# A change to a kernel

A Trainium2 kernel in raw Bass for eight cores. Each change is traced through the code before it is run; then its result is given, and at the end why.

## The inputs

From the reference program:

~~~python
kernel_name = 'mk_adj_resnorm_d1_adj_r2_81babd'
_drawn_inputs = setup_inputs
def setup_inputs(seed: int=0):
    np.random.seed(seed)
    _w = jnp.asarray
    def _rec_inputs():
        import jax
        import jax.numpy as jnp
        _gk = jax.random.key(seed)
        x = -0.000929 + 1 * jax.random.normal(jax.random.fold_in(_gk, 1), (2048, 256), jnp.float32)
        _w = (1.0 + jnp.arange(2048, dtype=jnp.float32)) ** (-0.5)
        _w = _w / _w.mean()
        _pij = jnp.clip(0.0078125 * _w[:, None] * _w[None, :], 0.0, 1.0)
        _a = jax.random.uniform(jax.random.fold_in(_gk, 2), (2048, 2048)) < _pij
        _af = _a.astype(jnp.float32)
        _af = _af * jax.random.uniform(jax.random.fold_in(_gk, 3), (2048, 2048), jnp.float32, 0.05, 5.22011)
        adj = _af
        return (x, adj)
    x, adj = _rec_inputs()
    def _L0_gnn_setup():
        import jax, jax.numpy as jnp
        import numpy as np
        N = 1024
        HID = 256
        H = 8
        key = jax.random.key(seed)
        ks = jax.random.split(key, 8)
        x = jax.random.normal(ks[0], (N, HID), dtype=jnp.float32)
        sp = jax.random.normal(ks[1], (N, N), dtype=jnp.float32)
        zero_mask = jax.random.uniform(ks[2], (N, N)) < 0.2
        spatial_encoding = jnp.where(zero_mask, 0.0, sp)
        edge_encoding = jax.random.normal(ks[3], (N, N), dtype=jnp.float32)
        s = 1.0 / np.sqrt(HID)
        Wq = jax.random.normal(ks[4], (HID, HID * H), dtype=jnp.float32) * s
        Wk = jax.random.normal(ks[5], (HID, HID * H), dtype=jnp.float32) * s
        Wv = jax.random.normal(ks[6], (HID, HID * H), dtype=jnp.float32) * s
        Wout = jax.random.normal(ks[7], (HID * H, HID), dtype=jnp.float32) * (1.0 / np.sqrt(HID * H))
        return {'x': x, 'spatial_encoding': spatial_encoding, 'edge_encoding': edge_encoding, 'Wq': Wq, 'Wk': Wk, 'Wv': Wv, 'Wout': Wout}
    _L0_gnn_all = _L0_gnn_setup()
    _L0_gnn_in = {k: v for k, v in _L0_gnn_all.items() if k in ('Wq', 'Wk', 'Wv', 'Wout')}
    del _L0_gnn_all
    return {'x': x, 'adj': adj, 'L0_gnn_Wq': _L0_gnn_in['Wq'], 'L0_gnn_Wk': _L0_gnn_in['Wk'], 'L0_gnn_Wv': _L0_gnn_in['Wv'], 'L0_gnn_Wout': _L0_gnn_in['Wout']}
def setup_inputs(seed=0):
    import zlib
    import numpy as np
    out = dict(_drawn_inputs(seed))
    spreads = {}
    factors = {}
    for name, (base, spread) in spreads.items():
        noise = np.random.default_rng([zlib.crc32(name.encode()), seed]).standard_normal(out[name].shape)
        drawn = base * np.exp(spread * noise) if base else spread * noise
        out[name] = jnp.asarray(drawn.astype(out[name].dtype))
    for name, factor in factors.items():
        out[name] = (out[name] * factor).astype(out[name].dtype)
    return out
~~~

## The kernel

This version passes the check below. Parts that the changes do not touch are left out, as marked.

~~~python
from contextlib import ExitStack
import concourse.bass as bass
from concourse import mybir
F32 = mybir.dt.float32
F32R = mybir.dt.float32r
ALU = mybir.AluOpType
ACT = mybir.ActivationFunctionType
AX = mybir.AxisListType
CORES = 8
P = 128
BANK = 512
MASKED = -1000000.0
EPS = 1e-5
def build_program(n, d, H):
    nc = bass.Bass("TRN2", target_bir_lowering=False)
    R = n // H
    T = d // P
    ST = R // P
    CP = H // 2
    PAIRS = H // 2
    ITEMS = PAIRS * CP
    WIDE = ST * 2 * R
    HALF_SCALE = 0.5 * float(d) ** -0.5
    assert T == 2 and ST == 2 and 2 * R == BANK and 2 * d == BANK and H == CORES and CP == 4
    def dram(name, shape, kind="ExternalInput"):
        return nc.dram_tensor(name, shape, F32, kind=kind).ap()
# ... lines 27 to 30 left out
    x_t = dram("x_t", [PAIRS, P, T * 2 * R])
# ... lines 32 to 36 left out
    def sb(name, shape, dt=F32):
        return ctx.enter_context(nc.sbuf_tensor(name, shape, dt))
    def sem(name):
        return ctx.enter_context(nc.semaphore(name))
    LOGITS = 10
    m_hi, m_lo = sb("m_hi", [P, CP, T, BANK], F32R), sb("m_lo", [P, CP, T, BANK], F32R)
# ... lines 43 to 49 left out
    xa_hi, xa_lo = sb("xa_hi", [P, WIDE], F32R), sb("xa_lo", [P, WIDE], F32R)
    xb_hi, xb_lo = sb("xb_hi", [P, WIDE], F32R), sb("xb_lo", [P, WIDE], F32R)
    staging, wo_raw = sb("staging", [P, WIDE]), sb("wo_raw", [P, T, d])
# ... lines 53 to 65 left out
    wv_raw = logits[LOGITS - CP:]
    wk_hi, wk_lo = ([cut[:, :, :].rearrange("p k (t e) -> p k t e", t=T) for cut in cuts] for cuts in (p_hi, p_lo))
    masks = [wv_lo[:, c, :, :].rearrange("p t e -> p (t e)") for c in range(CP)]
    all_masked = p_sum[1]
    ps = ctx.enter_context(nc.psum_tensor("ps_ring", [P, 5, BANK], F32))
    ps_m = ctx.enter_context(nc.psum_tensor("ps_misc", [P, BANK], F32))
    ps_o = ctx.enter_context(nc.psum_tensor("ps_o", [P, 2, BANK], F32))
    wq_in, wk_in = [sem(f"wq_in{e}") for e in range(T)], [sem(f"wk_in{piece}") for piece in range(CP + 2)]
    adj_in, wv_in = [sem(f"adj_in{c}") for c in range(CP)], [sem(f"wv_in{c}") for c in range(CP)]
    xt_in, xn_in, wo_in, res_in = sem("xt_in"), sem("xn_in"), sem("wo_in"), sem("res_in")
    const_steps = sem("const_steps")
    wq_hi_ready, wq_lo_ready = sem("wq_hi_ready"), sem("wq_lo_ready")
    wk_hi_ready, wk_lo_ready = sem("wk_hi_ready"), sem("wk_lo_ready")
    filled, evicted = sem("filled"), sem("evicted")
    mk_hi_ready, q_hi_ready, z_hi_ready = sem("mk_hi_ready"), sem("q_hi_ready"), sem("z_hi_ready")
    wv_hi_ready, wv_lo_ready = sem("wv_hi_ready"), sem("wv_lo_ready")
    xt_hi_ready, xt_lo_ready = sem("xt_hi_ready"), sem("xt_lo_ready")
    xn_hi_ready, xn_lo_ready = sem("xn_hi_ready"), sem("xn_lo_ready")
    wo_hi_ready, wo_lo_ready = sem("wo_hi_ready"), sem("wo_lo_ready")
    mask_ready, bias_ready, masks_joined = sem("mask_ready"), sem("bias_ready"), sem("masks_joined")
    keep_ps, keep_ready = sem("keep_ps"), sem("keep_ready")
    max_steps = [sem(f"max_steps{h}") for h in range(2)]
    keymax_ps, rowmax_ready, maxes_ps, maxes_ready = (
        sem("keymax_ps"), sem("rowmax_ready"), sem("maxes_ps"), sem("maxes_ready"))
    shifted, last_shifted, exp_ready = sem("shifted"), sem("last_shifted"), sem("exp_ready")
# ... lines 91 to 95 left out
    y_ps, y_added = sem("y_ps"), sem("y_added")
    stats_ready, moments_ready, std_ready, rstd_ready, normed = (
        sem("stats_ready"), sem("moments_ready"), sem("std_ready"), sem("rstd_ready"), sem("normed"))
    stored = sem("stored")
    Z_LAG, O_LAG = CP, CP + 1
    LAST = PAIRS - 1
    BY_DVE = ITEMS - CP
    BY_POOL_TILES = 2 * BY_DVE
    STEPS = 2 * CP
    WARM_UPS = 8
    wk_pieces = [(0, slice(0, 1), slice(e, e + 1)) for e in range(T)] + [(0, slice(1, 2), slice(0, T))]
    wk_pieces += [(c, slice(0, 2), slice(0, T)) for c in range(1, CP)]
    def fill_numbers():
        order = [("m", 0, 0), ("m", 1, 0), ("q", 0, 0), ("m", 2, 0), ("q", 0, 1), ("m", 3, 0)]
        for r in range(1, CP + 1):
            order += [("q", r, 0), ("s", r - 1, 0), ("q", r, 1), ("s", r - 1, 1)]
        order += [("s", CP, 0), ("s", CP, 1), ("q", CP + 1, 0), ("q", CP + 1, 1), ("z", 0, 0), ("z", 0, 1)]
        order += [("s", CP + 1, 0), ("s", CP + 1, 1), ("z", 1, 0), ("z", 1, 1)]
        for g in range(CP + 2, ITEMS - 1):
            order += [("q", g, 0), ("q", g, 1), ("s", g, 0), ("s", g, 1), ("z", g - Z_LAG, 0), ("z", g - Z_LAG, 1)]
        g = ITEMS - 1
        order += [("q", g, 0), ("q", g, 1), ("s", g, 0), ("z", g - Z_LAG, 0), ("z", g - Z_LAG, 1), ("s", g, 1)]
        for i in range(BY_DVE, ITEMS):
            order += [("z", i, 0), ("z", i, 1)]
        return {name: at for at, name in enumerate(order)}
    FILLS = fill_numbers()
    def fill(kind, i, j=0):
        return FILLS[kind, i, j]
    def bank_of(f, half):
        return sorted((2 * f % 5, (2 * f + 1) % 5))[half]
    def half_of(f, half):
        return ps[:, bank_of(f, half), :]
    def parts_of(f):
        if bank_of(f, 1) == bank_of(f, 0) + 1:
            return [(slice(0, 2), slice(bank_of(f, 0), bank_of(f, 0) + 2))]
        return [(slice(half, half + 1), slice(bank_of(f, half), bank_of(f, half) + 1)) for half in range(2)]
    def halves_of(f):
        return (0, 1) if bank_of(f, 0) == 2 * f % 5 else (1, 0)
    def in_z_home(i):
        return i in (1, 3)
    def in_qk_home(i):
        return i in (ITEMS - 3, ITEMS - 1)
    def qk_of(i):
        return (z_hi, z_lo) if in_z_home(i) else (qk_hi, qk_lo)
    def z_of(i):
        return (qk_hi, qk_lo) if in_qk_home(i) else (z_hi, z_lo)
    def o_home(p):
        return (qk_hi, qk_lo) if p == LAST - 1 else (z_hi, z_lo)
    def o_cut(p, part):
        return o_home(p)[part][:, 0, :, :, :]
    def wo_cut(p, h, part):
        return o_home(p)[part][:, 1, 0, :, :] if h else (wo_hi, wo_lo)[part][:, :, :]
    def xt_of(p):
        return (xb_hi, xb_lo) if p else (xa_hi, xa_lo)
    def xt_cut(p, part):
        return xt_of(p)[part][:, :].rearrange("p (t q) -> p t q", t=T)
    def xn_cut(part):
        return (xa_hi, xa_lo)[part][:, :].rearrange("p (h s e) -> p h s e", h=2, s=ST)
    def tile_no(i, h):
        return 2 * i + h
    def logits_of(i, h):
        return logits[tile_no(i, h) % LOGITS]
    def sums_after(i):
        p, c = divmod(i, CP)
        return p * (2 * CP - 1) + 2 * c + 1
    def maxes_after(i):
        p, c = divmod(i, CP)
        return p * STEPS + 2 * c + (2 if c == CP - 1 else 1)
    def y_last(s, h):
        return ps[:, 2 * s + h, 0:d]
    block = ctx.enter_context(nc.Block())
    @block.sync
    def _(sp):
        def load_xt(p):
            sp.dma_start(staging[:, :], x_t[p]).then_inc(xt_in, 16)
        def load_xn(p):
            sp.dma_start(staging[:, :], x_n[p]).then_inc(xn_in, 16)
        def load_wv(c):
            sp.wait_ge(wk_lo_ready, c + 3)
            sp.dma_start(wv_raw[c][:, :], wv[c]).then_inc(wv_in[c], 16)
        def load_wo(h):
            if h:
                sp.wait_ge(wo_lo_ready, h)
            else:
                sp.wait_ge(wq_lo_ready, T)
            sp.dma_start(wo_raw[:, :, :], wout[h]).then_inc(wo_in, 16)
        def load_wk(piece):
            c, blocks, es = wk_pieces[piece]
            sp.dma_start(wk_raw[c][:, blocks, es], wk_t[c, :, blocks, es]).then_inc(wk_in[piece], 16)
        def load_adj(c):
            sp.dma_start(bias[:, c, :], adj_t[c]).then_inc(adj_in[c], 16)
        load_wk(0)
        load_wk(1)
        load_wk(2)
        load_wk(3)
        load_xt(0)
        load_wk(4)
        load_wk(5)
        for c in range(CP):
            load_adj(c)
        sp.wait_ge(xt_lo_ready, 1)
        load_xt(1)
        sp.dma_start(acc[:, :, :], x_res).then_inc(res_in, 16)
        load_wo(0)
        for c in range(CP):
            load_wv(c)
        sp.wait_ge(xt_lo_ready, 2)
        load_xn(0)
        load_wo(1)
        for p in range(1, PAIRS):
            sp.wait_ge(xn_lo_ready, p)
            if p + 1 < PAIRS:
                load_xt(p + 1)
                if p > 1:
                    load_wo(2 * p - 2)
                    load_wo(2 * p - 1)
                sp.wait_ge(xt_lo_ready, p + 2)
                load_xn(p)
            else:
                load_xn(p)
                for h in range(2 * p - 2, H):
                    load_wo(h)
        for s in range(ST):
            sp.wait_ge(normed, s + 1)
            sp.dma_start(out[:, s, :], acc[:, s, :]).then_inc(stored, 16)
        sp.wait_ge(stored, 16 * ST)
    @block.tensor
    def _(pe):
        def claim(f, second):
            if f - 2 + second > 0:
                pe.wait_ge(evicted, f - 2 + second)
        def warm_up():
            pe.wait_ge(const_steps, 2)
            for _ in range(WARM_UPS):
                pe.matmul(ps_m[:, 0:P], ident[:, :], ident[:, :], start=True, stop=True)
            pe.wait_ge(wk_in[0], 16)
            for _ in range(WARM_UPS // 4):
                pe.matmul(ps_m[:, 0:P], ident[:, :], ident[:, :], start=True, stop=True)
        def stage_m(c):
            f = fill("m", c)
            claim(f, 1)
            for blocks in (slice(0, 1), slice(1, 2)) if c == 0 else (slice(0, 2),):
                def landed(e):
                    return next(n + 1 for n, (pair, part, es) in enumerate(wk_pieces)
                                if pair == c and part == blocks and es.start <= e < es.stop)
                def m_of(t):
                    return half_of(f, t).rearrange("p (k e) -> p k e", k=2)[:, blocks]
                def product(t, a, b, e, **kw):
                    return pe.matmul(m_of(t), (wq_hi, wq_lo)[a][:, e, t * P:(t + 1) * P],
                                     (wk_hi, wk_lo)[b][c % 2][:, blocks, e, :], **kw)
                for e in range(T):
                    pe.wait_ge(wq_hi_ready, e + 1)
                    pe.wait_ge(wk_hi_ready, landed(e))
                    for t in range(T):
                        product(t, 0, 0, e, start=e == 0, stop=False)
                for e in range(T):
                    pe.wait_ge(wq_lo_ready, e + 1)
                    for t in range(T):
                        product(t, 1, 0, e, start=False, stop=False)
                for e in range(T):
                    pe.wait_ge(wk_lo_ready, landed(e))
                    for t in range(T):
                        done = product(t, 0, 1, e, start=False, stop=e == T - 1)
            done.then_inc(filled, 1)
        def stage_q_high(i, k):
            p, c = divmod(i, CP)
            f = fill("q", i, k)
            claim(f, 0)
            if p == 0:
                pe.wait_ge(evicted, fill("m", c) + 1)
            pe.wait_ge(xt_hi_ready, p + 1)
            for at, t in enumerate(halves_of(f)):
                if at:
                    claim(f, 1)
                for a in range(2):
                    for e in range(T):
                        pe.matmul(half_of(f, t), (m_hi, m_lo)[a][:, c, e, k * d + t * P:k * d + (t + 1) * P],
                                  xt_cut(p, 0)[:, e, :], start=a == e == 0, stop=False)
        def stage_q_low(i, k):
            p, c = divmod(i, CP)
            f = fill("q", i, k)
            pe.wait_ge(xt_lo_ready, p + 1)
            for t in halves_of(f):
                for e in range(T):
                    done = pe.matmul(half_of(f, t), m_hi[:, c, e, k * d + t * P:k * d + (t + 1) * P],
                                     xt_cut(p, 1)[:, e, :], start=False, stop=e == T - 1)
            done.then_inc(filled, 1)
        def stage_q(i, k):
            stage_q_high(i, k)
            stage_q_low(i, k)
        def s_product(i, h, s, a, b, e, **kw):
            p = i // CP
            return pe.matmul(half_of(fill("s", i, h), s), xt_cut(p, a)[:, e, h * R + s * P:h * R + (s + 1) * P],
                             qk_of(i)[b][:, h, e, :, :], **kw)
        def stage_s_high(i, h):
            f = fill("s", i, h)
            claim(f, 0)
            pe.wait_ge(q_hi_ready, 2 * i + 2)
            for at, s in enumerate(halves_of(f)):
                if at:
                    claim(f, 1)
                for a in range(2):
                    for e in range(T):
                        s_product(i, h, s, a, 0, e, start=a == e == 0, stop=False)
        def stage_s_low(i, h):
            pe.wait_ge(evicted, fill("q", i, 1) + 1)
            for s in halves_of(fill("s", i, h)):
                for e in range(T):
                    done = s_product(i, h, s, 0, 1, e, start=False, stop=e == T - 1)
            done.then_inc(filled, 1)
        def stage_s(i, h):
            stage_s_high(i, h)
            stage_s_low(i, h)
        def z_product(i, h, t, a, b, s, **kw):
            return pe.matmul(half_of(fill("z", i, h), t), xn_cut(a)[:, h, s, t * P:(t + 1) * P],
                             (p_hi, p_lo)[b][h][:, s, :], **kw)
# ... lines 312 to 323 left out
        def stage_z_low(i, h):
            pe.wait_ge(p_lo_ready, tile_no(i, h) + 1)
            for t in halves_of(fill("z", i, h)):
                for s in range(ST):
                    done = z_product(i, h, t, 0, 1, s, start=False, stop=s == ST - 1)
            done.then_inc(filled, 1)
        def stage_z(i, h):
            stage_z_high(i, h)
            stage_z_low(i, h)
        def o_product(i, k, t, a, b, e, **kw):
            c = i % CP
            return pe.matmul(ps_o[:, t, :], (wv_hi, wv_lo)[a][:, c, e, k * d + t * P:k * d + (t + 1) * P],
                             z_of(i)[b][:, e, k, :, :], **kw)
# ... lines 337 to 347 left out
        def stage_o_low(i, k):
            c = i % CP
            pe.wait_ge(evicted, fill("z", i, 1) + 1)
            for t in range(T):
                for e in range(T):
                    done = o_product(i, k, t, 0, 1, e, start=False, stop=c == CP - 1 and k == 1 and e == T - 1)
            done.then_inc(o_ps, 1)
        def stage_o(i, k):
            stage_o_high(i, k)
            stage_o_low(i, k)
# ... lines 358 to 385 left out
        def spread_maxes(p, h):
            pe.wait_ge(rowmax_ready, 2 * p + h + 1)
            for s in range(ST):
                done = pe.transpose(ps_m[:, h * R + s * P:h * R + (s + 1) * P],
                                    rowmax[:, h, s:s + 1].to_broadcast([P, P]), ident[:, :])
            done.then_inc(maxes_ps, 1)
        def count_masked():
            pe.wait_ge(masks_joined, 2 * CP - 1)
            pe.wait_ge(const_steps, 3)
            for s in range(ST):
                for k in range(2):
                    done = pe.matmul(ps_m[:, 2 * s:2 * s + 2], all_masked[:, k * R + s * P:k * R + (s + 1) * P],
                                     ones[:, :], start=k == 0, stop=k == 1)
            done.then_inc(keep_ps, 1)
        def sum_probs(p):
            pe.wait_ge(sums_joined, 2 * (p + 1))
            pe.wait_ge(maxes_ready, min(2 * p + 4, H))
            for h in range(2):
                for s in range(ST):
                    at = 2 * (ST * h + s)
                    done = pe.matmul(ps_m[:, at:at + 2], p_sum[h][:, s * P:(s + 1) * P], ones[:, :],
                                     start=True, stop=True)
            done.then_inc(denom_ps, 1)
        def y_product(p, h, y, s, e, a, b, **kw):
            return pe.matmul(y, o_cut(p, a)[:, e, h, s * P:(s + 1) * P], wo_cut(p, h, b)[:, e, :],
                             skip_group_check=True, **kw)
        def stage_y(p, h):
            pe.wait_ge(o_lo_ready, p + 1)
            pe.wait_ge(wo_lo_ready, 2 * p + h + 1)
            for s in range(ST):
                for e in range(T):
                    for a, b in ((0, 0), (0, 1), (1, 0)):
                        done = y_product(p, h, ps_o[:, h, s * d:(s + 1) * d], s, e, a, b,
                                         start=s == e == a == b == 0, stop=e == T - 1 and a == 1)
            done.then_inc(y_ps, 1)
        def last_y_product(s, h, e, a, b, **kw):
            return y_product(LAST, h, y_last(s, h), s, e, a, b, **kw)
        def stage_last_y():
            pe.wait_ge(wo_lo_ready, H)
            pe.wait_ge(evicted, fill("z", ITEMS - 1, 1) + 1)
            pe.wait_ge(o_hi_ready, LAST + 1)
            for h in range(2):
# ... lines 428 to 434 left out
            pe.wait_ge(o_hi_ready, LAST + 2)
            for h in range(2):
                for s in range(ST):
                    for b in range(2):
                        last_y_product(s, h, 1, 0, b, start=False, stop=False)
                    pe.wait_ge(o_lo_ready, LAST + 2)
                    last_y_product(s, h, 1, 1, 0, start=False, stop=True).then_inc(y_ps, 1)
        warm_up()
        stage_m(0)
        stage_m(1)
        stage_q(0, 0)
        stage_m(2)
        stage_q(0, 1)
        stage_m(3)
        for r in range(1, CP + 1):
            stage_q(r, 0)
            if r == CP:
                count_masked()
            stage_s(r - 1, 0)
            stage_q(r, 1)
            stage_s(r - 1, 1)
        transpose_keymax(0, 0)
        stage_s(CP, 0)
        spread_maxes(0, 0)
# ... lines 459 to 527 left out
    def _(act):
        def cut_wq(e):
            act.wait_ge(wq_in[e], 16)
            act.activation(wq_hi[:, e, :], wq_raw[:, e, :], ACT.Copy).then_inc(wq_hi_ready, 1)
        def cut_wk(piece):
            c, blocks, es = wk_pieces[piece]
            act.wait_ge(wk_in[piece], 16)
            if c >= 2:
                act.wait_ge(filled, fill("m", c - 2) + 1)
            act.activation(wk_hi[c % 2][:, blocks, es], wk_raw[c][:, blocks, es], ACT.Copy).then_inc(wk_hi_ready, 1)
        def cut_m(c):
            act.wait_ge(filled, fill("m", c) + 1)
            for half, banks in parts_of(fill("m", c)):
                done = act.activation(m_hi[:, c, half, :], ps[:, banks, :], ACT.Copy, scale=HALF_SCALE)
            done.then_inc(mk_hi_ready, 1)
        def cut_wv(c):
            act.wait_ge(wv_in[c], 16)
            act.activation(wv_hi[:, c, :, :].rearrange("p t e -> p (t e)"), wv_raw[c][:, :],
                           ACT.Copy).then_inc(wv_hi_ready, 1)
        def cut_xt(p):
            act.wait_ge(xt_in, 16 * (p + 1))
            if p > 1:
                act.wait_ge(filled, fill("s", p * CP - 1, 1) + 1)
            act.activation(xt_of(p)[0][:, :], staging[:, :], ACT.Copy).then_inc(xt_hi_ready, 1)
        def cut_xn(p):
            act.wait_ge(xn_in, 16 * (p + 1))
            if p:
                act.wait_ge(filled, fill("z", p * CP - 1, 1) + 1)
            else:
                act.wait_ge(filled, fill("s", CP - 1, 1) + 1)
            act.activation(xa_hi[:, :], staging[:, :], ACT.Copy).then_inc(xn_hi_ready, 1)
        def cut_wo(p, h):
            act.wait_ge(wo_in, 16 * (2 * p + h + 1))
            if h == 0 and p == 0:
                act.wait_ge(filled, fill("m", CP - 1) + 1)
            elif h == 0:
                act.wait_ge(y_ps, 2 * p - 1)
            elif p == LAST:
                act.wait_ge(o_ps, 2 * (ITEMS - 1))
            else:
                act.wait_ge(o_ps, 2 * CP * (p + 1))
                if p == LAST - 1:
                    act.wait_ge(filled, fill("s", ITEMS - 1, 1) + 1)
            act.activation(wo_cut(p, h, 0), wo_raw[:, :, :], ACT.Copy).then_inc(wo_hi_ready, 1)
        def cut_q(i, k):
            f = fill("q", i, k)
            act.wait_ge(filled, f + 1)
            if i >= 2:
                before = {2: 0, 3: 1, 4: 2, 5: 4}.get(i, i - 1)
                act.wait_ge(filled, fill("s", before, 1) + 1)
            for half, banks in parts_of(f):
                done = act.activation(qk_of(i)[0][:, :, half, k, :].rearrange("p h t r -> p t h r"),
                                      ps[:, banks, :].rearrange("p t (h r) -> p t h r", h=2), ACT.Copy)
            done.then_inc(q_hi_ready, 1)
        def copy_maxes(p, h):
            act.wait_ge(maxes_ps, 2 * p + h + 1)
            if p:
                act.wait_ge(shifted, tile_no(p * CP - 1, h) + 1)
            act.activation(maxes[h][:, :], ps_m[:, h * R:(h + 1) * R], ACT.Copy).then_inc(maxes_ready, 1)
        def exps(i, h):
            if tile_no(i, h) < BY_POOL_TILES:
                act.wait_ge(shifted, tile_no(i, h) + 1)
            else:
                act.wait_ge(last_shifted, tile_no(i, h) - BY_POOL_TILES + 1)
            act.activation(logits_of(i, h)[:, :], logits_of(i, h)[:, :], ACT.Exp, scale=2.0).then_inc(exp_ready, 1)
        def cut_p(i, h):
            act.wait_ge(exp_ready, tile_no(i, h) + 1)
            if i:
                act.wait_ge(filled, fill("z", i - 1, h) + 1)
            act.activation(p_hi[h][:, :, :].rearrange("p s e -> p (s e)"), logits_of(i, h)[:, :],
                           ACT.Copy).then_inc(p_hi_ready, 1)
        def cut_z(i, h):
            f = fill("z", i, h)
            act.wait_ge(filled, f + 1)
            if i > BY_DVE + 1:
                act.wait_ge(o_ps, 2 * (i - 1))
# ... lines 604 to 609 left out
        def cut_o(p):
            act.wait_ge(o_ps, 2 * CP * (p + 1))
            if p == LAST - 1:
                act.wait_ge(filled, fill("s", ITEMS - 1, 1) + 1)
            act.activation(o_cut(p, 0).rearrange("p t h r -> p t (h r)"), ps_o[:, :, :],
                           ACT.Copy).then_inc(o_hi_ready, 1)
        def cut_last_o(t):
            act.wait_ge(o_ps, 2 * (ITEMS - 1) + t + 1)
            act.activation(o_cut(LAST, 0)[:, t, :, :].rearrange("p h r -> p (h r)"), ps_o[:, t, :],
                           ACT.Copy).then_inc(o_hi_ready, 1)
        for e in range(T):
            act.dma_start(wq_raw[:, e, :], wq_t[:, e, :]).then_inc(wq_in[e], 16)
        act.wait_ge(const_steps, 3)
        act.activation(table_warm[:, :], ones[:, :], ACT.Exp)
        cut_wk(0)
        cut_wq(0)
        cut_wk(1)
        cut_wq(1)
        cut_wk(2)
        cut_wk(3)
        cut_xt(0)
        cut_m(0)
        cut_wk(4)
        cut_m(1)
        cut_q(0, 0)
        cut_wk(5)
        cut_m(2)
        cut_q(0, 1)
        cut_m(3)
        cut_wo(0, 0)
        for r in range(1, CP + 1):
            cut_q(r, 0)
            if r == 1:
                cut_xt(1)
            elif r < CP:
                cut_wv(2 * (r - 2))
            cut_q(r, 1)
            if 1 < r < CP:
                cut_wv(2 * (r - 2) + 1)
        copy_maxes(0, 0)
        cut_xn(0)
        exps(0, 0)
        cut_p(0, 0)
        copy_maxes(0, 1)
        cut_q(CP + 1, 0)
        exps(0, 1)
        cut_p(0, 1)
# ... lines 657 to 724 left out
        cut_z(ITEMS - 1, 1)
        cut_wo(LAST, 1)
        for t in range(T):
            cut_last_o(t)
        act.wait_ge(moments_ready, ST)
        act.activation(std[:, :], moments[:, :, 1], ACT.Sqrt, bias=eps[:, :]).then_inc(std_ready, 1)
    @block.gpsimd
    def _(pool):
        def cut_xt(p):
            pool.wait_ge(xt_hi_ready, p + 1)
            if p > 1:
                pool.wait_ge(max_steps[1], maxes_after(p * CP - 1))
            pool.tensor_tensor(xt_of(p)[1][:, :], staging[:, :], xt_of(p)[0][:, :],
                               ALU.subtract).then_inc(xt_lo_ready, 1)
        def cut_xn(p):
            pool.wait_ge(xn_hi_ready, p + 1)
            pool.tensor_tensor(xa_lo[:, :], staging[:, :], xa_hi[:, :], ALU.subtract).then_inc(xn_lo_ready, 1)
        def cut_wo(p, h):
            pool.wait_ge(wo_hi_ready, 2 * p + h + 1)
            pool.tensor_tensor(wo_cut(p, h, 1), wo_raw[:, :, :], wo_cut(p, h, 0),
                               ALU.subtract).then_inc(wo_lo_ready, 1)
        def cut_wv(c):
            pool.wait_ge(max_steps[c % 2], maxes_after(1 + c // 2))
            pool.wait_ge(masks_joined, 2 * CP - 1)
            pool.wait_ge(bias_ready, c + 1)
            pool.wait_ge(wv_hi_ready, c + 1)
            pool.tensor_tensor(wv_lo[:, c, :, :].rearrange("p t e -> p (t e)"), wv_raw[c][:, :],
                               wv_hi[:, c, :, :].rearrange("p t e -> p (t e)"),
                               ALU.subtract).then_inc(wv_lo_ready, 1)
        def make_mask(c):
            pool.wait_ge(adj_in[c], 16)
            pool.tensor_scalar(masks[c], bias[:, c, :], 0.0, None, ALU.is_equal).then_inc(mask_ready, 1)
        def join_masks(c):
            pool.wait_ge(mask_ready, c + 1)
            if c == 0:
                pool.tensor_tensor(all_masked[:, :], masks[c][:, 0:BANK], masks[c][:, BANK:WIDE],
                                   ALU.mult).then_inc(masks_joined, 1)
            else:
                for s in range(ST):
                    pool.wait_ge(masks_joined, 2 * c - 1 + s)
                    pool.tensor_tensor(all_masked[:, :], all_masked[:, :], masks[c][:, s * BANK:(s + 1) * BANK],
                                       ALU.mult).then_inc(masks_joined, 1)
        def shift(i, h):
            pool.wait_ge(maxes_ready, 2 * (i // CP) + h + 1)
            if h == 0 and i > 1 and i % CP:
                pool.wait_ge(max_steps[1], maxes_after(i + Z_LAG - 1))
            tile = logits_of(i, h)[:, :].rearrange("p (k q) -> p k q", q=R)
            pool.tensor_tensor(tile, tile, maxes[h][:, :].unsqueeze(1).to_broadcast([P, WIDE // R, R]),
                               ALU.subtract).then_inc(shifted, 1)
        def sum_probs(i, h):
            p, c = divmod(i, CP)
            total, prob = p_sum[h], logits_of(i, h)
            pool.wait_ge(exp_ready, tile_no(i, h) + 1)
            if c == 0:
                if p:
                    pool.wait_ge(denom_ps, p)
                else:
                    pool.wait_ge(keep_ps, 1)
                pool.tensor_tensor(total[:, :], prob[:, 0:BANK], prob[:, BANK:WIDE], ALU.add).then_inc(summed[h], 1)
            else:
                pool.wait_ge(summed[h], sums_after(i - 1))
                pool.tensor_tensor(total[:, :], total[:, :], prob[:, 0:BANK], ALU.add).then_inc(summed[h], 1)
                pool.wait_ge(summed[h], sums_after(i) - 1)
                pool.tensor_tensor(total[:, :], total[:, :], prob[:, BANK:WIDE], ALU.add).then_inc(summed[h], 1)
        pool.memset(ident[:, :], 0.0).then_inc(const_steps, 1)
        pool.wait_ge(const_steps, 1)
        pool.affine_select(out=ident[:, :], in_=ident[:, :], compare_op=ALU.not_equal, fill=1.0, base=0,
                           pattern=[[-1, P]], channel_multiplier=1).then_inc(const_steps, 1)
        pool.memset(eps[:, :], EPS)
        pool.memset(ones[:, :], 1.0).then_inc(const_steps, 1)
        cut_xt(0)
        for c in range(CP):
            make_mask(c)
        cut_wo(0, 0)
        cut_xt(1)
        for c in range(CP):
            join_masks(c)
        for c in range(CP):
            cut_wv(c)
        shift(0, 0)
# ... lines 805 to 837 left out
    def _(dve):
        def cut_wq(e):
            dve.wait_ge(wq_hi_ready, e + 1)
            dve.tensor_tensor(wq_lo[:, e, :], wq_raw[:, e, :], wq_hi[:, e, :], ALU.subtract).then_inc(wq_lo_ready, 1)
        def cut_wk(piece):
            c, blocks, es = wk_pieces[piece]
            dve.wait_ge(wk_hi_ready, piece + 1)
            dve.tensor_tensor(wk_lo[c % 2][:, blocks, es], wk_raw[c][:, blocks, es], wk_hi[c % 2][:, blocks, es],
                              ALU.subtract).then_inc(wk_lo_ready, 1)
        def cut_m(c):
            dve.wait_ge(mk_hi_ready, c + 1)
            for half, banks in parts_of(fill("m", c)):
                done = dve.scalar_tensor_tensor(m_lo[:, c, half, :], ps[:, banks, :], HALF_SCALE, m_hi[:, c, half, :],
                                                ALU.mult, ALU.subtract)
            done.then_inc(evicted, 1)
        def make_bias(c):
            dve.wait_ge(mask_ready, c + 1)
            dve.scalar_tensor_tensor(bias[:, c, :], masks[c], 0.5 * MASKED, bias[:, c, :],
                                     ALU.mult, ALU.add).then_inc(bias_ready, 1)
        def make_keep():
            dve.wait_ge(keep_ps, 1)
            dve.tensor_scalar(keep[:, :], ps_m[:, 0:2 * ST].rearrange("p (s o) -> p s o", o=2)[:, :, 0],
                              2 * P - 0.5, None, ALU.is_lt).then_inc(keep_ready, 1)
        def cut_q(i, k):
            dve.wait_ge(q_hi_ready, 2 * i + k + 1)
            for half, banks in parts_of(fill("q", i, k)):
                hi, lo = (cut[:, :, half, k, :].rearrange("p h t r -> p t h r") for cut in qk_of(i))
                done = dve.tensor_tensor(lo, ps[:, banks, :].rearrange("p t (h r) -> p t h r", h=2), hi, ALU.subtract)
            done.then_inc(evicted, 1)
        def add_bias(i, h):
            c = i % CP
            f = fill("s", i, h)
            dve.wait_ge(filled, f + 1)
            dve.wait_ge(bias_ready, c + 1)
            old = tile_no(i, h) - LOGITS
            if old >= 0:
                dve.wait_ge(summed[h], sums_after(old // 2))
                dve.wait_ge(p_lo_ready, old + 1)
            elif old >= -CP:
                dve.wait_ge(wv_lo_ready, old + CP + 1)
            new, offset = (raw.rearrange("p (s q) -> p s q", s=ST) for raw in (logits_of(i, h)[:, :], bias[:, c, :]))
            for half, banks in parts_of(f):
                done = dve.tensor_tensor(new[:, half, :], ps[:, banks, :], offset[:, half, :], ALU.add)
            done.then_inc(evicted, 1)
        def join_maxes(i, h):
            p, c = divmod(i, CP)
            new, key = logits_of(i, h), keymax[h]
            dve.wait_ge(evicted, fill("s", i, h) + 1)
            if c == 0:
                if p:
                    dve.wait_ge(keymax_ps, 2 * (p - 1) + h + 1)
                dve.tensor_tensor(key[:, :], new[:, 0:BANK], new[:, BANK:WIDE], ALU.max).then_inc(max_steps[h], 1)
            else:
                for s in range(ST):
                    dve.wait_ge(max_steps[h], p * STEPS + 2 * c - 1 + s)
                    dve.tensor_tensor(key[:, :], key[:, :], new[:, s * BANK:(s + 1) * BANK],
                                      ALU.max).then_inc(max_steps[h], 1)
            if c == CP - 1:
                dve.wait_ge(max_steps[h], (p + 1) * STEPS - 1)
                dve.tensor_tensor(key[:, 0:R], key[:, 0:R], key[:, R:BANK], ALU.max).then_inc(max_steps[h], 1)
        def reduce_maxes(p, h):
            dve.wait_ge(keymax_ps, 2 * p + h + 1)
            if h:
                dve.wait_ge(maxes_ready, 2 * p + 1)
            dve.tensor_reduce(rowmax[:, h, :], ps_m[:, h * R:(h + 1) * R].rearrange("p (s k) -> p s k", s=ST), AX.X,
                              ALU.max).then_inc(rowmax_ready, 1)
        def shift(i, h):
            dve.wait_ge(maxes_ready, 2 * (i // CP) + h + 1)
            tile = logits_of(i, h)[:, :].rearrange("p (k q) -> p k q", q=R)
            dve.tensor_tensor(tile, tile, maxes[h][:, :].unsqueeze(1).to_broadcast([P, WIDE // R, R]),
                              ALU.subtract).then_inc(last_shifted, 1)
        def cut_p(i, h):
            dve.wait_ge(p_hi_ready, tile_no(i, h) + 1)
            dve.tensor_tensor(p_lo[h][:, :, :].rearrange("p s e -> p (s e)"), logits_of(i, h)[:, :],
                              p_hi[h][:, :, :].rearrange("p s e -> p (s e)"),
                              ALU.subtract).then_inc(p_lo_ready, 1)
        def cut_z(i, h):
            dve.wait_ge(z_hi_ready, 2 * i + h + 1)
            for half, banks in parts_of(fill("z", i, h)):
                hi, lo = (cut[:, half, :, h, :] for cut in z_of(i))
                done = dve.tensor_tensor(lo, ps[:, banks, :].rearrange("p t (k r) -> p t k r", k=2), hi, ALU.subtract)
            done.then_inc(evicted, 1)
        def cut_o(p):
            dve.wait_ge(o_hi_ready, p + 1)
            hi, lo = (o_cut(p, part).rearrange("p t h r -> p t (h r)") for part in range(2))
            dve.tensor_tensor(lo, ps_o[:, :, :], hi, ALU.subtract).then_inc(o_lo_ready, 1)
        def cut_last_o(t):
            dve.wait_ge(o_hi_ready, LAST + t + 1)
            hi, lo = (o_cut(LAST, part)[:, t, :, :].rearrange("p h r -> p (h r)") for part in range(2))
            dve.tensor_tensor(lo, ps_o[:, t, :], hi, ALU.subtract).then_inc(o_lo_ready, 1)
        def sum_probs(i, h):
            total, prob = p_sum[h], logits_of(i, h)
            dve.wait_ge(exp_ready, tile_no(i, h) + 1)
            dve.wait_ge(summed[h], sums_after(i - 1))
            dve.tensor_tensor(total[:, :], total[:, :], prob[:, 0:BANK], ALU.add).then_inc(summed[h], 1)
            dve.wait_ge(summed[h], sums_after(i) - 1)
            dve.tensor_tensor(total[:, :], total[:, :], prob[:, BANK:WIDE], ALU.add).then_inc(summed[h], 1)
        def join_sums(p):
            for h in range(2):
                total = p_sum[h]
                dve.wait_ge(summed[h], sums_after(CP * p + CP - 1))
                dve.tensor_tensor(total[:, 0:R], total[:, 0:R], total[:, R:BANK], ALU.add).then_inc(sums_joined, 1)
        def invert_sums(p):
            dve.wait_ge(denom_ps, p + 1)
            if p:
                dve.wait_ge(weight_ready, p)
            dve.reciprocal(rdenom[:, :, :].rearrange("p h s -> p (h s)"),
                           ps_m[:, 0:4 * ST].rearrange("p (s o) -> p s o", o=2)[:, :, 0]).then_inc(rdenom_ready, 1)
        def make_weights(p):
            dve.wait_ge(rdenom_ready, p + 1)
            if p:
                dve.wait_ge(y_added, 2 * ST * p)
            dve.tensor_tensor(weight[:, :, :], rdenom[:, :, :], keep[:, :].unsqueeze(1).to_broadcast([P, 2, ST]),
                              ALU.mult).then_inc(weight_ready, 1)
        def add_head(p, h):
            for s in range(ST):
# ... lines 954 to 959 left out
                dve.scalar_tensor_tensor(acc[:, s, :], ps_o[:, h, s * d:(s + 1) * d], weight[:, h, s:s + 1],
                                         acc[:, s, :], ALU.mult, ALU.add).then_inc(y_added, 1)
        def add_last(s, h):
            done = 2 * ST * LAST
            dve.wait_ge(y_ps, 2 * LAST + 2 * h + s + 1)
            dve.wait_ge(weight_ready, LAST + 1)
            dve.wait_ge(y_added, done + s + 1 if h else done)
            dve.scalar_tensor_tensor(acc[:, s, :], y_last(s, h), weight[:, h, s:s + 1],
                                     acc[:, s, :], ALU.mult, ALU.add).then_inc(y_added, 1)
        def normalise():
            for h in range(2):
# ... lines 971 to 980 left out
            dve.wait_ge(rstd_ready, 1)
            for s in range(ST):
                dve.tensor_scalar(acc[:, s, :], acc[:, s, :], moments[:, s, 0:1], rstd[:, s:s + 1],
                                  ALU.subtract, ALU.mult).then_inc(normed, 1)
        cut_wq(0)
        cut_wk(0)
        cut_wq(1)
        cut_wk(1)
        cut_wk(2)
        cut_wk(3)
        cut_m(0)
        cut_wk(4)
        cut_m(1)
        cut_q(0, 0)
        cut_wk(5)
        cut_m(2)
        make_bias(0)
        cut_q(0, 1)
        make_bias(1)
        cut_m(3)
        for r in range(1, CP + 1):
            cut_q(r, 0)
            add_bias(r - 1, 0)
            join_maxes(r - 1, 0)
            if r == 1:
                make_bias(2)
            if r == CP:
                make_keep()
            cut_q(r, 1)
            add_bias(r - 1, 1)
            if r == CP:
                reduce_maxes(0, 0)
            join_maxes(r - 1, 1)
            if r == 1:
                make_bias(3)
        add_bias(CP, 0)
        reduce_maxes(0, 1)
        add_bias(CP, 1)
        cut_p(0, 0)
        cut_q(CP + 1, 0)
        cut_q(CP + 1, 1)
        cut_p(0, 1)
        cut_z(0, 0)
        join_maxes(CP, 0)
# ... lines 1025 to 1108 left out
def kernel(x, adj, L0_gnn_Wq, L0_gnn_Wk, L0_gnn_Wv, L0_gnn_Wout):
# ... lines 1110 to 1113 left out
    H = wq.shape[1] // d
    R, T, CP, ST, PAIRS = n // H, d // P, H // 2, n // H // P, H // 2
# ... lines 1116 to 1137 left out
~~~

## The check

Each version is built for the chip and then run in the instruction-level simulator with its race detector on. The run must end, and the outputs must be finite and agree with the reference within bounds. A version can fail by a data race, a semaphore race, a deadlock, NaN or inf, wrong values, a read of memory that it has not written, or a refusal by the build. The simulator fills memory that was never written with NaN and refuses most reads of bytes that still belong to an earlier tile. The race detector takes semaphore waits and drains, with what follows from them, as order. Queue order serves between TensorE's matmuls and transposes, except in the row-tile case below; on another engine it does not order a compute instruction's write after an earlier compute instruction's read, whatever the distance. It also counts as data races, when nothing orders them, two engines on one PSUM bank and 32-partition quadrant, reads included; two matmuls from different row tiles of one tiling mode into one bank and quadrant; and two Pool instructions in which different Q7 cores both read or both write the same 16 partitions, the cores being counted from each operand's start partition. A wait on an engine's compute instruction covers its earlier compute instructions. Most reads of SBUF or PSUM bytes last written under another tensor's name are refused, padding included.

## Change 1, to the kernel above

~~~diff
--- before.py
+++ after.py
@@ -72,12 +72,15 @@
     ps_o = ctx.enter_context(nc.psum_tensor("ps_o", [P, 2, BANK], F32))
     wq_in, wk_in = [sem(f"wq_in{e}") for e in range(T)], [sem(f"wk_in{piece}") for piece in range(CP + 2)]
     adj_in, wv_in = [sem(f"adj_in{c}") for c in range(CP)], [sem(f"wv_in{c}") for c in range(CP)]
+    first_xt_in = [sem(f"first_xt_in{e}") for e in range(T)]
     xt_in, xn_in, wo_in, res_in = sem("xt_in"), sem("xn_in"), sem("wo_in"), sem("res_in")
     const_steps = sem("const_steps")
     wq_hi_ready, wq_lo_ready = sem("wq_hi_ready"), sem("wq_lo_ready")
     wk_hi_ready, wk_lo_ready = sem("wk_hi_ready"), sem("wk_lo_ready")
     filled, evicted = sem("filled"), sem("evicted")
     mk_hi_ready, q_hi_ready, z_hi_ready = sem("mk_hi_ready"), sem("q_hi_ready"), sem("z_hi_ready")
+    second_filled, block_hi_ready, second_lo_ready = sem("second_filled"), sem("block_hi_ready"), sem("second_lo_ready")
+    first_xt_hi, first_xt_lo = sem("first_xt_hi"), sem("first_xt_lo")
     wv_hi_ready, wv_lo_ready = sem("wv_hi_ready"), sem("wv_lo_ready")
     xt_hi_ready, xt_lo_ready = sem("xt_hi_ready"), sem("xt_lo_ready")
     xn_hi_ready, xn_lo_ready = sem("xn_hi_ready"), sem("xn_lo_ready")
@@ -102,12 +105,13 @@
     BY_DVE = ITEMS - CP
     BY_POOL_TILES = 2 * BY_DVE
     STEPS = 2 * CP
-    WARM_UPS = 8
+    WARM_UPS = 10
     wk_pieces = [(0, slice(0, 1), slice(e, e + 1)) for e in range(T)] + [(0, slice(1, 2), slice(0, T))]
     wk_pieces += [(c, slice(0, 2), slice(0, T)) for c in range(1, CP)]
     def fill_numbers():
-        order = [("m", 0, 0), ("m", 1, 0), ("q", 0, 0), ("m", 2, 0), ("q", 0, 1), ("m", 3, 0)]
-        for r in range(1, CP + 1):
+        order = [("m", 0, 0), ("q", 0, 0), ("q", 0, 1), ("m", 1, 0), ("m", 2, 0)]
+        order += [("q", 1, 0), ("m", 3, 0), ("s", 0, 0), ("q", 1, 1), ("s", 0, 1)]
+        for r in range(2, CP + 1):
             order += [("q", r, 0), ("s", r - 1, 0), ("q", r, 1), ("s", r - 1, 1)]
         order += [("s", CP, 0), ("s", CP, 1), ("q", CP + 1, 0), ("q", CP + 1, 1), ("z", 0, 0), ("z", 0, 1)]
         order += [("s", CP + 1, 0), ("s", CP + 1, 1), ("z", 1, 0), ("z", 1, 1)]
@@ -161,11 +165,16 @@
     def maxes_after(i):
         p, c = divmod(i, CP)
         return p * STEPS + 2 * c + (2 if c == CP - 1 else 1)
+    def first_m(k):
+        return ps_o[:, :, :] if k else ps[:, bank_of(0, 0):bank_of(0, 1) + 1, :]
     def y_last(s, h):
         return ps[:, 2 * s + h, 0:d]
     block = ctx.enter_context(nc.Block())
     @block.sync
     def _(sp):
+        def load_first_xt(e):
+            half = slice(e * BANK, (e + 1) * BANK)
+            sp.dma_start(staging[:, half], x_t[0][:, half]).then_inc(first_xt_in[e], 16)
         def load_xt(p):
             sp.dma_start(staging[:, :], x_t[p]).then_inc(xt_in, 16)
         def load_xn(p):
@@ -187,19 +196,20 @@
         load_wk(0)
         load_wk(1)
         load_wk(2)
+        for e in range(T):
+            load_first_xt(e)
         load_wk(3)
-        load_xt(0)
         load_wk(4)
         load_wk(5)
         for c in range(CP):
             load_adj(c)
-        sp.wait_ge(xt_lo_ready, 1)
+        sp.wait_ge(first_xt_lo, T)
         load_xt(1)
         sp.dma_start(acc[:, :, :], x_res).then_inc(res_in, 16)
         load_wo(0)
         for c in range(CP):
             load_wv(c)
-        sp.wait_ge(xt_lo_ready, 2)
+        sp.wait_ge(xt_lo_ready, 1)
         load_xn(0)
         load_wo(1)
         for p in range(1, PAIRS):
@@ -209,7 +219,7 @@
                 if p > 1:
                     load_wo(2 * p - 2)
                     load_wo(2 * p - 1)
-                sp.wait_ge(xt_lo_ready, p + 2)
+                sp.wait_ge(xt_lo_ready, p + 1)
                 load_xn(p)
             else:
                 load_xn(p)
@@ -229,7 +239,7 @@
             for _ in range(WARM_UPS):
                 pe.matmul(ps_m[:, 0:P], ident[:, :], ident[:, :], start=True, stop=True)
             pe.wait_ge(wk_in[0], 16)
-            for _ in range(WARM_UPS // 4):
+            for _ in range(WARM_UPS // 5):
                 pe.matmul(ps_m[:, 0:P], ident[:, :], ident[:, :], start=True, stop=True)
         def stage_m(c):
             f = fill("m", c)
@@ -239,7 +249,8 @@
                     return next(n + 1 for n, (pair, part, es) in enumerate(wk_pieces)
                                 if pair == c and part == blocks and es.start <= e < es.stop)
                 def m_of(t):
-                    return half_of(f, t).rearrange("p (k e) -> p k e", k=2)[:, blocks]
+                    bank = ps_o[:, t, :] if blocks == slice(1, 2) else half_of(f, t)
+                    return bank.rearrange("p (k e) -> p k e", k=2)[:, blocks]
                 def product(t, a, b, e, **kw):
                     return pe.matmul(m_of(t), (wq_hi, wq_lo)[a][:, e, t * P:(t + 1) * P],
                                      (wk_hi, wk_lo)[b][c % 2][:, blocks, e, :], **kw)
@@ -256,14 +267,30 @@
                     pe.wait_ge(wk_lo_ready, landed(e))
                     for t in range(T):
                         done = product(t, 0, 1, e, start=False, stop=e == T - 1)
-            done.then_inc(filled, 1)
+                if blocks == slice(1, 2):
+                    done.then_inc(second_filled, 1)
+                else:
+                    done.then_inc(filled, 1)
+        def stage_first_q_high():
+            f = fill("q", 0, 0)
+            pe.wait_ge(evicted, fill("m", 0) + 1)
+            for e in range(T):
+                pe.wait_ge(first_xt_hi, e + 1)
+                for t in halves_of(f):
+                    for a in range(2):
+                        pe.matmul(half_of(f, t), (m_hi, m_lo)[a][:, 0, e, t * P:(t + 1) * P],
+                                  xt_cut(0, 0)[:, e, :], start=a == e == 0, stop=False)
         def stage_q_high(i, k):
             p, c = divmod(i, CP)
             f = fill("q", i, k)
             claim(f, 0)
             if p == 0:
                 pe.wait_ge(evicted, fill("m", c) + 1)
-            pe.wait_ge(xt_hi_ready, p + 1)
+                if c == 0:
+                    pe.wait_ge(second_lo_ready, 1)
+                pe.wait_ge(first_xt_hi, T)
+            else:
+                pe.wait_ge(xt_hi_ready, p)
             for at, t in enumerate(halves_of(f)):
                 if at:
                     claim(f, 1)
@@ -274,7 +301,10 @@
         def stage_q_low(i, k):
             p, c = divmod(i, CP)
             f = fill("q", i, k)
-            pe.wait_ge(xt_lo_ready, p + 1)
+            if p == 0:
+                pe.wait_ge(first_xt_lo, T)
+            else:
+                pe.wait_ge(xt_lo_ready, p)
             for t in halves_of(f):
                 for e in range(T):
                     done = pe.matmul(half_of(f, t), m_hi[:, c, e, k * d + t * P:k * d + (t + 1) * P],
@@ -441,12 +471,17 @@
                     last_y_product(s, h, 1, 1, 0, start=False, stop=True).then_inc(y_ps, 1)
         warm_up()
         stage_m(0)
+        stage_first_q_high()
+        stage_q_low(0, 0)
+        stage_q(0, 1)
         stage_m(1)
-        stage_q(0, 0)
         stage_m(2)
-        stage_q(0, 1)
+        stage_q(1, 0)
         stage_m(3)
-        for r in range(1, CP + 1):
+        stage_s(0, 0)
+        stage_q(1, 1)
+        stage_s(0, 1)
+        for r in range(2, CP + 1):
             stage_q(r, 0)
             if r == CP:
                 count_masked()
@@ -534,7 +569,16 @@
             act.wait_ge(wk_in[piece], 16)
             if c >= 2:
                 act.wait_ge(filled, fill("m", c - 2) + 1)
+                act.wait_ge(second_filled, 1)
             act.activation(wk_hi[c % 2][:, blocks, es], wk_raw[c][:, blocks, es], ACT.Copy).then_inc(wk_hi_ready, 1)
+        def cut_first_m(k):
+            cols = slice(k * d, (k + 1) * d)
+            if k:
+                act.wait_ge(second_filled, 1)
+            else:
+                act.wait_ge(filled, fill("m", 0) + 1)
+            act.activation(m_hi[:, 0, :, cols], first_m(k)[:, :, cols], ACT.Copy,
+                           scale=HALF_SCALE).then_inc(block_hi_ready, 1)
         def cut_m(c):
             act.wait_ge(filled, fill("m", c) + 1)
             for half, banks in parts_of(fill("m", c)):
@@ -544,8 +588,12 @@
             act.wait_ge(wv_in[c], 16)
             act.activation(wv_hi[:, c, :, :].rearrange("p t e -> p (t e)"), wv_raw[c][:, :],
                            ACT.Copy).then_inc(wv_hi_ready, 1)
+        def cut_first_xt(e):
+            half = slice(e * BANK, (e + 1) * BANK)
+            act.wait_ge(first_xt_in[e], 16)
+            act.activation(xa_hi[:, half], staging[:, half], ACT.Copy).then_inc(first_xt_hi, 1)
         def cut_xt(p):
-            act.wait_ge(xt_in, 16 * (p + 1))
+            act.wait_ge(xt_in, 16 * p)
             if p > 1:
                 act.wait_ge(filled, fill("s", p * CP - 1, 1) + 1)
             act.activation(xt_of(p)[0][:, :], staging[:, :], ACT.Copy).then_inc(xt_hi_ready, 1)
@@ -626,25 +674,28 @@
         cut_wk(1)
         cut_wq(1)
         cut_wk(2)
+        cut_first_m(0)
+        for e in range(T):
+            cut_first_xt(e)
+        cut_first_m(1)
         cut_wk(3)
-        cut_xt(0)
-        cut_m(0)
+        cut_q(0, 0)
         cut_wk(4)
+        cut_q(0, 1)
         cut_m(1)
-        cut_q(0, 0)
         cut_wk(5)
         cut_m(2)
-        cut_q(0, 1)
+        cut_q(1, 0)
         cut_m(3)
         cut_wo(0, 0)
-        for r in range(1, CP + 1):
+        cut_xt(1)
+        cut_q(1, 1)
+        for r in range(2, CP + 1):
             cut_q(r, 0)
-            if r == 1:
-                cut_xt(1)
-            elif r < CP:
+            if r < CP:
                 cut_wv(2 * (r - 2))
             cut_q(r, 1)
-            if 1 < r < CP:
+            if r < CP:
                 cut_wv(2 * (r - 2) + 1)
         copy_maxes(0, 0)
         cut_xn(0)
@@ -731,7 +782,7 @@
     @block.gpsimd
     def _(pool):
         def cut_xt(p):
-            pool.wait_ge(xt_hi_ready, p + 1)
+            pool.wait_ge(xt_hi_ready, p)
             if p > 1:
                 pool.wait_ge(max_steps[1], maxes_after(p * CP - 1))
             pool.tensor_tensor(xt_of(p)[1][:, :], staging[:, :], xt_of(p)[0][:, :],
@@ -792,7 +843,6 @@
                            pattern=[[-1, P]], channel_multiplier=1).then_inc(const_steps, 1)
         pool.memset(eps[:, :], EPS)
         pool.memset(ones[:, :], 1.0).then_inc(const_steps, 1)
-        cut_xt(0)
         for c in range(CP):
             make_mask(c)
         cut_wo(0, 0)
@@ -844,8 +894,17 @@
             dve.wait_ge(wk_hi_ready, piece + 1)
             dve.tensor_tensor(wk_lo[c % 2][:, blocks, es], wk_raw[c][:, blocks, es], wk_hi[c % 2][:, blocks, es],
                               ALU.subtract).then_inc(wk_lo_ready, 1)
+        def cut_first_m(k):
+            cols = slice(k * d, (k + 1) * d)
+            dve.wait_ge(block_hi_ready, k + 1)
+            dve.scalar_tensor_tensor(m_lo[:, 0, :, cols], first_m(k)[:, :, cols], HALF_SCALE, m_hi[:, 0, :, cols],
+                                     ALU.mult, ALU.subtract).then_inc(second_lo_ready if k else evicted, 1)
+        def cut_first_xt(e):
+            half = slice(e * BANK, (e + 1) * BANK)
+            dve.wait_ge(first_xt_hi, e + 1)
+            dve.tensor_tensor(xa_lo[:, half], staging[:, half], xa_hi[:, half], ALU.subtract).then_inc(first_xt_lo, 1)
         def cut_m(c):
-            dve.wait_ge(mk_hi_ready, c + 1)
+            dve.wait_ge(mk_hi_ready, c)
             for half, banks in parts_of(fill("m", c)):
                 done = dve.scalar_tensor_tensor(m_lo[:, c, half, :], ps[:, banks, :], HALF_SCALE, m_hi[:, c, half, :],
                                                 ALU.mult, ALU.subtract)
@@ -987,23 +1046,32 @@
         cut_wq(1)
         cut_wk(1)
         cut_wk(2)
+        cut_first_m(0)
+        for e in range(T):
+            cut_first_xt(e)
+        cut_first_m(1)
         cut_wk(3)
-        cut_m(0)
+        cut_q(0, 0)
         cut_wk(4)
+        cut_q(0, 1)
         cut_m(1)
-        cut_q(0, 0)
         cut_wk(5)
         cut_m(2)
         make_bias(0)
-        cut_q(0, 1)
+        cut_q(1, 0)
         make_bias(1)
         cut_m(3)
-        for r in range(1, CP + 1):
+        add_bias(0, 0)
+        join_maxes(0, 0)
+        make_bias(2)
+        cut_q(1, 1)
+        add_bias(0, 1)
+        join_maxes(0, 1)
+        make_bias(3)
+        for r in range(2, CP + 1):
             cut_q(r, 0)
             add_bias(r - 1, 0)
             join_maxes(r - 1, 0)
-            if r == 1:
-                make_bias(2)
             if r == CP:
                 make_keep()
             cut_q(r, 1)
@@ -1011,8 +1079,6 @@
             if r == CP:
                 reduce_maxes(0, 0)
             join_maxes(r - 1, 1)
-            if r == 1:
-                make_bias(3)
         add_bias(CP, 0)
         reduce_maxes(0, 1)
         add_bias(CP, 1)
~~~

### Trace

1. The hunks in order.
 - Semaphores added: `first_xt_in[2]`, `second_filled`, `block_hi_ready`, `second_lo_ready`, `first_xt_hi`, `first_xt_lo`.
 - `WARM_UPS` 10 with `// 5`; `fill_numbers` reorders the early fills.
 - `first_m(k)` names `ps` banks 0-1 or both `ps_o` banks.
 - SP: x_t[0] arrives in two halves of `staging`; the `xt_in`/`xt_lo_ready` counts drop by one.
 - PE: `stage_m(0)` puts its second block in `ps_o`; `stage_first_q_high` is new; waits and call order change.
 - ACT and DVE: `cut_first_m` and `cut_first_xt` are new; call orders change; `mk_hi_ready` counts drop by one.
 - Pool: `cut_xt(0)` is removed and the `cut_xt` count drops by one.

2. Fill numbers. New order: m0=0, q00=1, q01=2, m1=3, m2=4, q10=5, m3=6, s00=7, q11=8, s01=9. The old list also held ten entries here, ending s00=7, q11=8, s01=9, so everything from q20=10 keeps its number.
 PE calls: `stage_m(0)`, q00, q01, m1, m2, q10, m3, s00, q11, s01, then r=2: q20, s10, q21, s11. `filled` therefore counts in fill order.
 DVE calls: `cut_first_m(0)`, `cut_q(0,0)`, `cut_q(0,1)`, `cut_m(1)`, `cut_m(2)`, `cut_q(1,0)`, `cut_m(3)`, `add_bias(0,0)`, `cut_q(1,1)`, `add_bias(0,1)`. `evicted` agrees, since `cut_first_m(1)` raises `second_lo_ready` instead.

3. Ring banks. Fill f uses 2f%5 and (2f+1)%5: f0 0,1; f1 2,3; f2 4,0; f3 1,2; f4 3,4; f5 0,1; f6 2,3; f7 4,0. Does `stage_first_q_high`, which has no `claim`, overwrite anything? Banks 2,3 are fresh, and a claim for f=1 would wait for at most 0.
 q01: `halves_of(2)` is (1,0), so bank 4 comes first; `claim(2,1)` waits `evicted` 1 before bank 0. m1 waits `evicted` 2, freeing bank 1 (f0) and bank 2 (f1). m2 waits 3, q10 waits 4, m3 waits 5. q01 is split over banks 0 and 4, which `parts_of` handles. Each bank's last reader precedes its next writer.

4. The split of m0. `bank = ps_o[:, t, :] if blocks == slice(1, 2) else half_of(f, t)`: block 0 writes columns 0-255 of banks 0,1, and block 1 writes columns 256-511 of the two `ps_o` banks. Only c=0 has `slice(1, 2)`; later pairs use `slice(0, 2)`. `start=e == 0` clears bits over a bank, as the Trainium skill's PSUM page says, and the two blocks no longer share a bank. `first_m(k)[:, :, cols]` reads exactly those columns, so no unwritten PSUM is touched.
 Could ACT or DVE on fill 0 collide with PE on block 1? The banks differ. ACT waits `second_filled` 1 before reading `ps_o`, and DVE waits `block_hi_ready` 2, so those two are ordered as well.

5. Reuse of `ps_o`. `stage_o_low` waits for a z eviction, and `stage_o_high` is left out. The question closes without it: PE waits `second_lo_ready` 1 in `stage_q(0,1)`, before any later instruction in its stream, and that increment follows both the DVE read and, through `block_hi_ready`, the ACT read.

6. First q. `pe.wait_ge(evicted, fill("m", 0) + 1)` is 1: DVE has written `m_lo` columns 0-255, having waited for ACT's `m_hi`. k=0 reads only those columns. `first_xt_hi` e+1 covers `xa_hi[:, e*512:(e+1)*512]`, which `xt_cut(0,0)[:, e, :]` reads. Loop order e, t, a: e=0, a=0 starts each of the two banks once; a=1 and e=1 accumulate. `stage_q_low(0,0)` waits `first_xt_lo` 2 and stops. q01 uses columns 256-511, closed by `second_lo_ready`.

7. Staging. Each half has its own DMA semaphore, so 16 is unambiguous. `load_xt(1)` waits `first_xt_lo` 2; DVE's subtraction followed ACT's copy, so both readers of both halves are done. Then `xt_in` is 16 for p=1 and `cut_xt(1)` waits `16 * p`=16; `xt_hi_ready` 1, Pool waits 1, `xt_lo_ready` 1, `load_xn(0)` waits 1. At p=2: 32, 2, 2, and SP in trip p=1 waits `p + 1`=2. The last, p=3: 48, 3, 3, SP's trip 2 waiting 3. PE waits `xt_hi_ready` p and `xt_lo_ready` p.

8. Weight buffers. wk_hi[0] and wk_lo[0] are reused for pair 2. Does `filled` 1 still prove that m0 is finished? It does not, because block 1 signals elsewhere; the added `act.wait_ge(second_filled, 1)` supplies it. DVE writes wk_lo[0] after `wk_hi_ready` 5, hence later than that wait. For pair 3, `filled` fill(m,1)+1=4 covers m1.
 `cut_wo(0, 0)` waits `filled` 7, which is m3, and PE's earlier work is covered, in case its buffer held wq. `load_wv` and its `wk_lo_ready` counts do not change, because DVE still cuts pieces 0 to 5 in order.

9. Earlier q writes. `cut_q(1,0)` can now write `z_hi`/`z_lo` before m3 has finished. Does m3 read anything there? The printed aliases place wk in `p_hi`/`p_lo`; the waits on `cut_wo` and `load_wo` tie wq to the wo buffers. The allocation lines are left out, but nothing printed puts m3's operands in z. `cut_q(2,0)` still waits s01, `filled` 10.

10. Deadlock. ACT after `cut_wk(2)` waits `filled` 1. PE's block 0 needs wq_hi 2, wk_hi 2, wq_lo 2, wk_lo 2, all produced earlier by ACT and DVE. Block 1 needs wk piece 2, also cut earlier.
 m1 needs piece 3 and `evicted` 2. ACT does `cut_wk(3)`, `cut_q(0,0)`, and DVE follows in the same order. `cut_wk(5)` waits for m1, already issuable. `cut_q(0,1)` needs q01, whose only wait beyond those of q00 is for `second_lo_ready`, raised ahead of `cut_q(0,1)` on DVE. m3 needs piece 5, cut before `cut_m(2)`.
 s00 claims `evicted` 5 and 6 and needs `q_hi_ready` 2; q11 claims 6 and 7; s01 claims 7 and 8. `add_bias(0,0)` needs `bias_ready` 1, and `make_bias(0)` is earlier on DVE. Pool's masks need only adj. `cut_xt(1)` on ACT needs a load that waits on `first_xt_lo`, already raised. No cycle.

11. Counts and operands. `mk_hi_ready` starts at m1, so `cut_m(c)` waiting c is exact. Each new counter has one incrementing engine. The DVE subtraction for `xa_lo` has both inputs at partition 0, and the activation and `scalar_tensor_tensor` from PSUM have one PSUM input. Removing Pool's `cut_xt(0)` removes only an x wait; `make_mask` keeps `adj_in`. Seven extra semaphores stay few beside the 256 on the core, of which some are reserved. The warm-up trailing count is still 2.

12. Weighing. The riskiest new access is the rewriting of wk_hi[0] after block 1 was given another semaphore, closed by `act.wait_ge(second_filled, 1)`; next is `ps_o` reuse, closed by `pe.wait_ge(second_lo_ready, 1)`. No fault followed from any step. What remains is the unseen allocation lines. The forecast is a pass.

Verdict before the run: it passes the check (chance of passing: 88 in 100).

### Result

The version passed the check. It also gave the right result on a Trainium2 chip.

## Why change 1 passed

A near version failed with a data race:

~~~text
PsumBankConflict: PSUM bank conflict (core 0): Activation READ(ps_ring) and the earlier PE WRITE(ps_ring) both use PSUM bank 0, partitions 0-31, and nothing orders them: the earlier instruction is PE instruction #35 and engine Activation is only synchronized with PE instructions through #24.
Prior Instruction I-156 :  PE Matmult out=[dt.float32@ps_ring_set+256:[[2560, 128], [1, 256]]] in=[dt.float32r@p_lo0_set+768:[[1024, 128], [1, 256]], dt.float32r@wo_hi_set+256:[[512, 128], [1, 128]]] start_tensor_calc=False stop_tensor_calc=True tile_size=(128, 128) tile_position=(0, 0) 
[cut]
~~~

From that version to this one (the hunks that bear on the fault; 4 others are left out):

~~~diff
--- before.py
+++ after.py
@@ -166,4 +166,6 @@
         p, c = divmod(i, CP)
         return p * STEPS + 2 * c + (2 if c == CP - 1 else 1)
+    def first_m(k):
+        return ps_o[:, :, :] if k else ps[:, bank_of(0, 0):bank_of(0, 1) + 1, :]
     def y_last(s, h):
         return ps[:, 2 * s + h, 0:d]
@@ -248,5 +250,6 @@
                                 if pair == c and part == blocks and es.start <= e < es.stop)
                 def m_of(t):
-                    return half_of(f, t).rearrange("p (k e) -> p k e", k=2)[:, blocks]
+                    bank = ps_o[:, t, :] if blocks == slice(1, 2) else half_of(f, t)
+                    return bank.rearrange("p (k e) -> p k e", k=2)[:, blocks]
                 def product(t, a, b, e, **kw):
                     return pe.matmul(m_of(t), (wq_hi, wq_lo)[a][:, e, t * P:(t + 1) * P],
@@ -564,12 +570,13 @@
             if c >= 2:
                 act.wait_ge(filled, fill("m", c - 2) + 1)
+                act.wait_ge(second_filled, 1)
             act.activation(wk_hi[c % 2][:, blocks, es], wk_raw[c][:, blocks, es], ACT.Copy).then_inc(wk_hi_ready, 1)
         def cut_first_m(k):
-            f, cols = fill("m", 0), slice(k * d, (k + 1) * d)
+            cols = slice(k * d, (k + 1) * d)
             if k:
-                act.wait_ge(filled, f + 1)
-            else:
-                act.wait_ge(block_filled, 1)
-            act.activation(m_hi[:, 0, :, cols], ps[:, bank_of(f, 0):bank_of(f, 1) + 1, cols], ACT.Copy,
+                act.wait_ge(second_filled, 1)
+            else:
+                act.wait_ge(filled, fill("m", 0) + 1)
+            act.activation(m_hi[:, 0, :, cols], first_m(k)[:, :, cols], ACT.Copy,
                            scale=HALF_SCALE).then_inc(block_hi_ready, 1)
         def cut_m(c):
~~~

The place at risk is the second block of `stage_m(0)`. PE computes it while ACT and DVE read the first block. `bank = ps_o[:, t, :] if blocks == slice(1, 2) else half_of(f, t)` sends it to the `ps_o` banks, and `first_m(k)` makes the readers follow.

The near version kept both blocks in ring banks 0 and 1, in different columns. Its ACT read waited only for `block_filled`. The message's write, `ps_ring_set+256`, is 256 columns wide and reads `p_lo0`: a second-block product with the low cut of wk. The counts fit: 10 + 2 warm-ups and 12 products of block 0 give PE instruction #24, and #35 is the eleventh of the 12 products of block 1, the one with e=1 and t=0, as its operands show. The reader is `cut_first_m(0)` on ACT: `cut_first_m(1)` waited for `filled`.

The rule, stated by the message and by the Trainium skill's PSUM page, is that two engines may not touch one bank and quadrant unordered, even at disjoint columns.

Moving the block needs two more orders, and both are present: ACT waits for `second_filled` 1 before it rewrites wk_hi[0], and PE has `pe.wait_ge(second_lo_ready, 1)` before it uses the new columns or later reuses `ps_o`. ACT's wait stands already in `cut_first_m(1)`, which runs before `cut_wk(4)`; the one added in `cut_wk` repeats it. Dropping the PE wait is not run.

The trace in hindsight. The forecast was right. Step 4 decided it: the two blocks of m0 no longer share a bank, so ACT and DVE read fill 0 while PE writes elsewhere. That is exactly the near version's conflict. Steps 5 and 8 close what the move opens.

Steps 8 and 12 credit the wait added in `cut_wk`, and the order holds without it: ACT has already waited for `second_filled` 1 in `cut_first_m(1)`.

Step 9 rested on left-out allocation lines when it took nothing of m3 to lie in z; it likewise tied wq to the wo buffers. The near version's message supports both in part, its product reading `p_lo0` and `wo_hi`, and the pass settles the rest for the simulator. The chip gave the right result as well.

To carry over. When an accumulation is split so that readers may start on its first part, check that the part still being written by PE lies in another PSUM bank or another 32-partition quadrant, since disjoint columns do not separate engines. Then check that each engine that relied on the single completion count has also waited for the second part before it touches what that part reads or writes.
